# A change to a kernel

A Trainium2 kernel in raw Bass. Each change is traced through the code before it is run; then its result is given, and at the end why.

## The inputs

From the reference program:

~~~python
kernel_name = 'mk_sandwich_d2_jaxref_r8_893c63'
~~~

The reference program's inputs, by name, type and shape:

~~~text
L0_attn_x: float32 [4, 512, 256]
L0_attn_A_log: float32 [256, 16]
L0_attn_D: float32 [256]
L0_attn_W_xproj: float32 [96, 256]
L0_attn_W_dt: float32 [256, 64]
L0_attn_b_dt: float32 [256]
L0_ffn_gamma: float32 [256]
L0_ffn_beta: float32 [256]
L0_ffn_weight: float32 [256, 256]
L0_ffn_bias: float32 [256]
L0_ffn_alpha: float32 [256]
L1_attn_W_delta: float32 [256, 128]
L1_attn_W_dt: float32 [128, 256]
L1_attn_b_dt: float32 [256]
L1_attn_W_B: float32 [256, 16]
L1_attn_W_C: float32 [256, 16]
L1_attn_A_log: float32 [256, 16]
L1_attn_D: float32 [256]
L1_ffn_gate_w: float32 [16, 256]
L1_ffn_w1: float32 [16, 176, 256]
L1_ffn_w2: float32 [16, 256, 176]
L1_ffn_w3: float32 [16, 176, 256]
L1_ffn_sw1: float32 [352, 256]
L1_ffn_sw2: float32 [256, 352]
L1_ffn_sw3: float32 [352, 256]
~~~

## The kernel

This version passes the check below. Parts that the changes do not touch are left out, as marked.

~~~python
import concourse.bass as bass
from concourse import mybir
from contextlib import ExitStack
F32 = mybir.dt.float32
BF16 = mybir.dt.bfloat16
U32 = mybir.dt.uint32
ALU = mybir.AluOpType
ACT = mybir.ActivationFunctionType
AX = mybir.AxisListType
P = 128
D = 256
H = D // P
BATCH, SEQ = 4, 512
T = BATCH * SEQ
C = T // P
CQ = 4
Q = C // CQ
N = 16
RANK = (64, 128)
E = 16
ES = 18
INTER = 176
IR = INTER - P
SR = 2 * INTER - 2 * P
EPS = 1e-5
UNITS = N * H
STEPS = BATCH * N
STATE_RING, ABAR_RING, CREP_RING, V_RING, B_RING = 8, 4, 4, 4, 4
TILES = 2 * T // P + E - 1
LOADS = 4
# ... lines 31 to 33 left out
SHARED_FIRST = 13
ZERO_TILES = 2
def sandwich_kernel(nc, x, eye, a_log, d_skip, w_in, w_dt, b_dt, gamma, beta, weight, bias, alpha,
                    gate_wt, upper, counts, w13, w2, w2s, row_id, c_rows, x_sorted, y_tok, out):
    ctx = ExitStack()
    with ctx:
        def sb(name, shape, dt=F32):
            return ctx.enter_context(nc.sbuf_tensor(name, shape, dt))
        def sem(name):
            return ctx.enter_context(nc.semaphore(name))
        X = sb("residual", [P, C, D])
        tok_a = sb("tok_a", [P, C, D])
# ... lines 46 to 62 left out
        f_moe = rings[:, 0:C * D].rearrange("p (c d) -> p c d", c=C)
# ... lines 64 to 114 left out
        inv_p = [(inv_p0[0], slice(0, C // 2)), (inv_p0[1], slice(C // 2, C)), (inv_p1, slice(0, C))]
# ... lines 116 to 122 left out
        tile_ef = sb("tile_ef", [P, TILES])
        tile_e = sb("tile_e", [P, TILES], U32)
        y_k = [tok_a, w13_sb[:, 0].rearrange("p e i -> p (e i)")[:, 0:C * D].rearrange("p (c d) -> p c d", c=C)]
        st6 = sb("st6", [P, C, 6])
        mom = sb("mom", [P, C, 2])
# ... lines 128 to 135 stand in the diff
        silu = sb("silu", [P, 2, INTER])
        gated = sb("gated", [P, 2, 2 * INTER])
        gatedT = sb("gatedT", [P, 2, 4, P])
        early = w13_sb[:, :, :, :].rearrange("p h e i -> p (h e i)")
        f_tok = [early[:, 0:C * D].rearrange("p (c d) -> p c d", c=C),
# ... lines 141 to 143 left out
        bank = [ctx.enter_context(nc.psum_tensor(f"bank{i}", [P, 512], F32)) for i in range(8)]
        ysum = bank[4:6]
        ysum_of = [bank[4:6], bank[6:8]]
        work = bank[6:8]
        logits = [b[:, 0:CQ * E].rearrange("p (c e) -> p c e", c=CQ) for b in bank[2:2 + Q]]
        ld_ident, ld_ffn, ld_gate, ld_w13, ld_w2, stored = (
            sem(n) for n in ("ld_ident", "ld_ffn", "ld_gate", "ld_w13", "ld_w2", "stored"))
        ld_x = [sem(f"ld_x{q}") for q in range(Q)]
        ld_win, ld_dt, ld_ssm = ([sem(f"{n}{l}") for l in range(2)] for n in ("ld_win", "ld_dt", "ld_ssm"))
        dve_done = sem("dve_done")
        var_ready, std_ready = sem("var_ready"), sem("std_ready")
        scale_ready = sem("scale_ready")
        norm_ready = sem("norm_ready")
        tr_ready, tr_copied = sem("tr_ready"), sem("tr_copied")
        ytr_ready, ytr_copied = sem("ytr_ready"), sem("ytr_copied")
# ... lines 159 to 165 stand in the diff
        exp_ready, w_ready, err_ready, ln_ready = (
            sem(n) for n in ("exp_ready", "w_ready", "err_ready", "ln_ready"))
        dt_ready, u_ready, u0_ready = sem("dt_ready"), sem("u_ready"), sem("u0_ready")
        a_exp_ready, a_ready = sem("a_exp_ready"), sem("a_ready")
        bc_copied, btok_ready, btok_copied = sem("bc_copied"), sem("btok_ready"), sem("btok_copied")
        utr_ready, utr_copied = sem("utr_ready"), sem("utr_copied")
        c_stored = [sem(f"c_stored{q}") for q in range(Q)]
        crep_loaded = [sem(f"crep_loaded{k}") for k in range(CREP_RING)]
        v_ready, v_dve_ready = sem("v_ready"), sem("v_dve_ready")
        abar_ready, b_ready, h_ready, hc_ready = (
            sem(n) for n in ("abar_ready", "b_ready", "h_ready", "hc_ready"))
        state_free = sem("state_free")
        gT_cleared = sem("gT_cleared")
        ysum_free = sem("ysum_free")
        fsign_in, fsign_out, fwT_ready, fwT_copied = (
            sem(n) for n in ("fsign_in", "fsign_out", "fwT_ready", "fwT_copied"))
        ffn_ready = sem("ffn_ready")
        gate_ready, sm_in, sm_out = sem("gate_ready"), sem("sm_in"), sem("sm_out")
        up_ready, silu_ready, gated_ready, gT_ready, gT_copied, moe_ready, moe_copied = (
            sem(n) for n in ("up_ready", "silu_ready", "gated_ready", "gT_ready", "gT_copied", "moe_ready", "moe_copied"))
        onehot_ready, prefix_ready, slots_ready, experts_ready = (
            sem(n) for n in ("onehot_ready", "prefix_ready", "slots_ready", "experts_ready"))
        zeros_ready, sorted_zeroed, sorted_ready = sem("zeros_ready"), sem("sorted_zeroed"), sem("sorted_ready")
        x_loaded = [sem(f"x_loaded{k}") for k in range(LOADS)]
        y_stored = [sem(f"y_stored{k}") for k in range(LOADS)]
        xt_ready, xt_copied, tup_ready, tsilu_ready, tgated_ready, tgT_ready, tgT_copied, ty_ready, ty_copied = (
            sem(n) for n in ("xt_ready", "xt_copied", "tup_ready", "tsilu_ready", "tgated_ready", "tgT_ready",
                             "tgT_copied", "ty_ready", "ty_copied"))
        y_loaded = [sem(f"y_loaded{q}") for q in range(Q)]
        inverse_in, inverse_ready, rows_ready = sem("inverse_in"), sem("inverse_ready"), sem("rows_ready")
        out_ready = sem("out_ready")
# ... lines 197 to 204 stand in the diff
        def y_bank(q, j):
            return ysum_of[0][j] if q == 0 else bank[j]
        def norm_of(name, l):
            return {"y_add": (f_tok[l - 1], f_tok[l - 1], y_normed), "f_norm": (tok_a, X, g_normed),
                    "r_add": (f_tok[0], f_tok[0], r_normed), "m_norm": (f_moe, f_moe, m_normed)}[name]
        block = ctx.enter_context(nc.Block())
        @block.sync
        def _(sp):
            def load_x(q):
                g = slice(q * CQ, (q + 1) * CQ)
                sp.dma_start(X[:, g, :], x.rearrange("(c p) d -> p c d", p=P)[:, g, :]).then_inc(ld_x[q], 16)
# ... lines 216 to 226 left out
            for dst, src in ((gamma_sb, gamma), (beta_sb, beta), (bias_sb, bias), (alpha_sb, alpha)):
                sp.dma_start(dst[:, :], src).then_inc(ld_ffn, 16)
# ... lines 229 to 252 left out
            for s in range(STEPS):
                load_c(0, s)
                lo, hi = s * TILES // STEPS, (s + 1) * TILES // STEPS
                if hi > lo:
                    sp.dma_start(x_tiles[lo:hi].rearrange("t p d -> (t p) d"), zeros[:, :]).then_inc(sorted_zeroed, 16)
# ... lines 258 to 267 left out
            sp.dma_start(w2_last, w2s[2 * P:2 * INTER, :]).then_inc(ld_w2, 16)
# ... lines 269 to 282 left out
            for c in range(0, C, 2):
                sp.wait_ge(out_ready, c // 2 + 1)
                sp.dma_start(out.rearrange("(c p) d -> p c d", p=P)[:, c:c + 2, :], X[:, c:c + 2, :]).then_inc(stored, 16)
            sp.wait_ge(stored, 16 * C // 2)
        @block.vector
        def _(dve):
            steps = [0]
            norms = [0]
            stat_of = {}
            def done(ins, times=1):
                steps[0] += times
                return ins.then_inc(dve_done, 1)
            def settle():
                dve.wait_ge(dve_done, steps[0])
            def stat(src, q, ready=None, count=0, each=1):
                for c in range(q * CQ, (q + 1) * CQ):
# ... lines 299 to 301 left out
                    done(dve.bn_stats(st6[:, c, :], src[:, c, :]))
                settle()
                for c in range(q * CQ, (q + 1) * CQ):
                    ins = dve.bn_aggr(mom[:, c, :], st6[:, c, :])
                ins.then_inc(var_ready, 1)
                norms[0] += 1
                stat_of[q] = norms[0]
            def scale(name, q):
                g = slice(q * CQ, (q + 1) * CQ)
                dve.wait_ge(std_ready, stat_of[q])
                done(dve.reciprocal(rstd[:, g], std[:, g]))
                settle()
# ... lines 314 to 319 stand in the diff
                k = l * Q + q
                if name == "x_stat":
                    if l == 0:
                        dve.wait_ge(ld_x[q], 16)
                        stat(X, q)
                    elif l == 1:
# ... lines 326 to 333 stand in the diff
                elif name == "b_cols":
                    if q == 1:
                        b_columns(l)
                        if l == 0:
                            for i in range(2):
                                ssm_weights(i)
# ... lines 340 to 345 stand in the diff
                        dve.tensor_scalar(w_buf[:, h, t], uT[:, h, t], 1.0, None, ALU.add).then_inc(w_ready, 1)
                    for h in range(H):
                        i = k * H + h + 1
                        dve.wait_ge(w_ready, i)
                        dve.scalar_tensor_tensor(uT[:, h, t], w_buf[:, h, t], -1.0, uT[:, h, t], ALU.add,
                                                 ALU.subtract).then_inc(err_ready, 1)
                    for h in range(H):
                        dve.wait_ge(err_ready, k * H + h + 1)
                        done(dve.tensor_tensor(dtT[:, h, t], dtT[:, h, t], uT[:, h, t], ALU.subtract))
                elif name == "dt":
                    settle()
                    for h in range(H):
                        dve.wait_ge(ln_ready, k * H + h + 1)
                        dve.tensor_tensor(dtT[:, h, t], dtT[:, h, t], w_buf[:, h, t], ALU.add).then_inc(dt_ready, 1)
# ... lines 360 to 365 stand in the diff
                elif name == "y_stat":
                    stat(f_tok[l - 1], q, ytr_copied, ((l - 1) * Q + q) * 2, 2)
                elif name == "y_add":
                    scale(name, q)
                elif name == "f_stat":
                    stat(X, q, y_added, q * CQ)
                elif name == "f_norm":
                    scale(name, q)
                elif name == "f_mm":
                    for h in range(H):
                        dve.wait_ge(ffn_ready, q * H + h + 1)
                        dve.tensor_scalar(feat_a[:, h, t], bank[4 + h][:, :], bias_sb[:, h:h + 1], alpha_sb[:, h:h + 1],
                                          ALU.add, ALU.mult).then_inc(scaled, 1)
                elif name == "r_stat":
# ... lines 380 to 405 stand in the diff
                    if q == 0:
                        dve.wait_ge(ld_gate, 64)
                    for k in range(2):
                        done(dve.tensor_tensor(onehot[k][:, g, :], iota_e.unsqueeze(1).to_broadcast([P, CQ, E]),
                                               top2[:, g, k:k + 1].to_broadcast([P, CQ, E]), ALU.is_equal))
                    settle()
                    dve.tensor_tensor(picked[:, g, :], onehot[0][:, g, :], onehot[1][:, g, :], ALU.add).then_inc(onehot_ready, 1)
            def ssm_weights(l):
                dve.wait_ge(ld_ssm[l], 32)
                dve.wait_ge(a_exp_ready, l + 1)
                dve.tensor_scalar(a_sb[l][:, :, :], a_sb[l][:, :, :], -1.0, None, ALU.mult).then_inc(a_ready, 1)
            def b_columns(l):
                dve.wait_ge(btok_ready, l + 1)
                dve.tensor_copy(b_tok[:, :, :], bank[0][:, :].rearrange("p (c k) -> p c k", c=C)[:, :, 0:N])\
                   .then_inc(btok_copied, 1)
            def input_part(l, s):
# ... lines 422 to 425 left out
                dve.tensor_scalar(v_ring[:, s % V_RING, CQ - 1, :], tok_a[:, c, :], b_tok[:, c, n:n + 1], None, ALU.mult)\
                   .then_inc(v_dve_ready, 1)
            def y_out(l, b):
                dve.wait_ge(state_free, l * BATCH * UNITS + (b + 1) * UNITS)
                for h in range(H):
                    t = slice(b * SEQ, (b + 1) * SEQ)
                    dve.scalar_tensor_tensor(yT[:, h, t], feat_a[:, h, t], dskip_sb[l][:, h:h + 1], ysum_of[b % 2][h][:, :],
                                             ALU.mult, ALU.add).then_inc(ysum_free, 1)
            def scan(l):
# ... lines 435 to 441 left out
                for s in range(STEPS):
                    for h in range(H):
# ... lines 444 to 448 left out
                        dve.tensor_tensor_scan(state[:, u % STATE_RING, :], abar[:, u % ABAR_RING, :], bank[u % B_RING][:, :],
                                               0.0, ALU.mult, ALU.add).then_inc(h_ready, 1)
# ... lines 451 to 454 left out
            def ffn_weights():
# ... lines 456 to 458 left out
                for h in range(H):
                    done(dve.bn_stats(st6[:, C - H + h, :], fw_sb[:, h, :]))
                settle()
                for h in range(H):
                    done(dve.bn_aggr(mom[:, C - H + h, :], st6[:, C - H + h, :]))
                settle()
                for h in range(H):
                    ins = dve.tensor_scalar(fw_sb[:, h, :], fw_sb[:, h, :], mom[:, C - H + h, 0:1], None, ALU.subtract)
                ins.then_inc(fsign_in, 1)
# ... lines 468 to 470 left out
            dve.memset(eps_sb[:, :], EPS)
            dve.memset(eps2_sb[:, :], EPS * EPS)
            for name, q in in_turn(into_ssm, range(Q)):
                stage(name, q, 0)
            scan(0)
# ... lines 476 to 490 stand in the diff
            settle()
            done(dve.tensor_tensor_scan(chunk_end.rearrange("p e c -> p (e c)"), not_first,
                                        chunk_count.rearrange("p e c -> p (e c)"), 0.0, ALU.mult, ALU.add))
            shared_gates(2)
            settle()
            done(dve.tensor_tensor(more_rows, chunk_end[:, :, C - 1:C].to_broadcast([P, E, E]),
                                   iota_rows.unsqueeze(1).to_broadcast([P, E, E]), ALU.is_gt))
            settle()
            done(dve.tensor_reduce(tiles_e[:, :], more_rows, AX.X, ALU.add))
            done(dve.tensor_tensor(chunk_end, chunk_end, chunk_count, ALU.subtract))
            settle()
            done(dve.tensor_tensor_scan(tile_end[:, :], ones[:, 0:E], tiles_e[:, :], 0.0, ALU.mult, ALU.add))
            settle()
            done(dve.tensor_tensor(row0[:, :], tile_end[:, :], tiles_e[:, :], ALU.subtract))
            settle()
            done(dve.tensor_scalar(row0[:, :], row0[:, :], float(P), None, ALU.mult))
            settle()
            done(dve.tensor_tensor(chunk_end, chunk_end, row0[:, :].unsqueeze(2).to_broadcast([P, E, C]), ALU.add))
            settle()
            done(dve.tensor_tensor(slot, work[0][:, 0:C * E].rearrange("p (c e) -> p c e", c=C),
# ... lines 511 to 534 left out
            for k in range(2):
# ... lines 536 to 543 left out
                dve.tensor_tensor(inv_tile[:, k, :, 0:TILES], inv_tile[:, k, :, TILES:],
                                  iota_block[:, k, :].unsqueeze(2).to_broadcast([P, C, TILES]), ALU.mult).then_inc(inverse_in, 1)
                dve.wait_ge(inverse_in, 2 * k + 1)
                dve.tensor_scalar(inv_tile[:, k, :, TILES:], inv_tile[:, k, :, TILES:], row_sb[:, 0:1], None,
                                  ALU.mult).then_inc(inverse_in, 1)
                shared_gates(2)
            def token_rows():
# ... lines 551 to 556 left out
                dve.tensor_tensor(dest[:, :], inv_sb[:, :], spare_sb[:, :], ALU.add).then_inc(rows_ready, 1)
            done(dve.tensor_scalar(spare_sb[:, :], iota_tile, float(P), row_sb[:, 0:1], ALU.mult, ALU.add))
            shared_gates(2 * INVERSE_AT + 2 - shared_done[0])
            token_rows()
            def tile_in(at, i):
                dve.wait_ge(xt_ready, at(i + 1))
                dve.tensor_copy(tile_xT[:, i % 2].rearrange("p h t -> p (h t)"), work[i % 2][:, 0:D]).then_inc(xt_copied, 1)
            def tile_gate(at, i):
                dve.wait_ge(tsilu_ready, at(i + 1))
                dve.tensor_tensor(gated[:, i % 2, 0:INTER], silu[:, i % 2, :], bank[i % 2][:, INTER:2 * INTER],
                                  ALU.mult).then_inc(tgated_ready, 1)
# ... lines 568 to 570 left out
                dve.wait_ge(ty_ready, at(i + 1))
                dve.tensor_copy(tile_y[:, i % LOADS, :], ysum[i % 2][:, 0:D]).then_inc(ty_copied, 1)
            def tile_step(at, i):
                if i >= 0:
                    tile_gate(at, i)
                if i + 2 < TILES:
# ... lines 577 to 587 stand in the diff
                    for j in range(CQ + 1):
                        for k, c in ((0, q * CQ + j), (1, q * CQ + j - 1)):
                            if not 0 <= c - q * CQ < CQ:
                                continue
                            if k == 0:
# ... lines 593 to 599 stand in the diff
                    stat(f_moe, q)
                elif name == "m_norm":
                    scale(name, q)
                else:
                    for c in range(q * CQ, (q + 1) * CQ, 2):
                        dve.wait_ge(m_normed, c + 2)
                        dve.tensor_tensor(X[:, c:c + 2, :], X[:, c:c + 2, :], f_moe[:, c:c + 2, :], ALU.add).then_inc(out_ready, 1)
        @block.scalar
        def _(act):
            roots, norms = [0], [0]
            def root(q, twice=False):
                g = slice(q * CQ, (q + 1) * CQ)
                roots[0] += 1
                act.wait_ge(var_ready, roots[0])
                act.activation(std[:, g], mom[:, g, 1], ACT.Sqrt, bias=eps2_sb[:, 0:1] if twice else eps_sb[:, 0:1],
                               scale=1.0 + EPS if twice else 1.0).then_inc(std_ready, 1)
            def normalise(name, q, l):
                norms[0] += 1
                act.wait_ge(scale_ready, norms[0])
                dst, src, signal = norm_of(name, l)
# ... lines 620 to 625 stand in the diff
                k = l * Q + q
                if name in ("x_stat", "y_stat", "f_stat", "r_stat", "m_stat"):
                    root(q, name == "f_stat")
                elif name in ("y_add", "f_norm", "r_add", "m_norm"):
                    normalise(name, q, l)
                elif name == "turn":
                    for h in range(H):
                        act.wait_ge(tr_ready, k * H + h + 1)
                        act.activation(feat_a[:, h, t], work[h][:, :], ACT.Copy).then_inc(tr_copied, 1)
                elif name == "proj":
                    act.wait_ge(proj_ready, 2 * k + 1 - Q if l else k + 1)
                    r = RANK[1] if l else RANK[0] + 2 * N
                    act.activation(dtpT[0:r, t], bank[0][0:r, :], ACT.Copy).then_inc(proj_copied, 1)
                    if l:
                        act.wait_ge(proj_ready, 2 * k + 2 - Q)
                        act.activation(bcT[:, t], bank[1][0:2 * N, :], ACT.Copy).then_inc(bc_copied, 1)
                elif name == "b_cols":
                    if l == 0 and q == 0:
                        for i in range(2):
                            act.wait_ge(ld_ssm[i], 32)
                            act.activation(a_sb[i][:, :, :], a_sb[i][:, :, :], ACT.Exp).then_inc(a_exp_ready, 1)
                elif name == "pre":
# ... lines 648 to 655 left out
                    for h in range(H):
                        act.wait_ge(pre_used, k * H + h + 1)
                        act.activation(uT[:, h, t], uT[:, h, t], ACT.Exp, scale=-1.0).then_inc(exp_ready, 1)
# ... lines 659 to 666 left out
                elif name == "u_turn":
                    if l == 0 and q == Q - 1:
                        act.wait_ge(fwT_ready, 1)
                        act.activation(fw_signT[:, :, :], bank[1][:, 0:D].bitcast(BF16).rearrange("p (h d) -> p h d", h=H),
                                       ACT.Copy).then_inc(fwT_copied, 1)
                    for j in range(2):
                        act.wait_ge(utr_ready, k * 2 + j + 1)
                        act.activation(tok_a[:, q * CQ + 2 * j:q * CQ + 2 * j + 2, :],
                                       bank[4 + j][:, :].rearrange("p (c d) -> p c d", c=2), ACT.Copy).then_inc(utr_copied, 1)
                elif name == "y_turn":
                    for j in range(2):
                        act.wait_ge(ytr_ready, ((l - 1) * Q + q) * 2 + j + 1)
                        act.activation(f_tok[l - 1][:, q * CQ + 2 * j:q * CQ + 2 * j + 2, :],
                                       y_bank(q, j)[:, :].rearrange("p (c d) -> p c d", c=2), ACT.Copy).then_inc(ytr_copied, 1)
                elif name == "f_turn":
                    if q == 0:
                        act.wait_ge(ld_ffn, 80)
                    for h in range(H):
                        act.wait_ge(ftr_ready, q * H + h + 1)
# ... lines 686 to 693 stand in the diff
                        act.activation(f_tok[0][:, q * CQ + 2 * j:q * CQ + 2 * j + 2, :],
                                       bank[j][:, :].rearrange("p (c d) -> p c d", c=2), ACT.Copy).then_inc(ftok_copied, 1)
            def scan(l):
                base = l * BATCH * UNITS
                def input_part(s):
# ... lines 699 to 701 left out
                    for j in range(CQ - (s % 2 == 0)):
                        c = b * CQ + j
                        ins = act.activation(v_ring[:, s % V_RING, j, :], tok_a[:, c, :], ACT.Copy, scale=b_tok[:, c, n:n + 1])
                    ins.then_inc(v_ready, 1)
                def decay(s):
                    b, n = s // N, s % N
                    for h in range(H):
# ... lines 709 to 711 left out
                        act.activation(abar[:, u % ABAR_RING, :], dtT[:, h, b * SEQ:(b + 1) * SEQ], ACT.Exp,
                                       scale=a_sb[l][:, h, n:n + 1]).then_inc(abar_ready, 1)
# ... lines 714 to 723 left out
                    if s + AHEAD < STEPS:
                        input_part(s + AHEAD)
            for name, q in in_turn(into_ssm, range(Q)):
                stage(name, q, 0)
            scan(0)
# ... lines 729 to 742 stand in the diff
                        act.activation(gatedT[:, k, 0:2, :], bank[2 + k][:, 0:2 * P].rearrange("p (a b) -> p a b", a=2), ACT.Copy)
                        act.activation(gatedT[0:SR, k, 2, :], bank[2 + k][0:SR, 2 * P:3 * P], ACT.Copy).then_inc(gT_copied, 1)
# ... lines 745 to 750 stand in the diff
            def tile_step(at, i):
                if 0 <= i + 1 < TILES:
                    act.wait_ge(tup_ready, at(i + 2))
                    act.activation(silu[:, (i + 1) % 2, :], bank[(i + 1) % 2][:, 0:INTER], ACT.Silu).then_inc(tsilu_ready, 1)
                if i >= 0:
                    act.wait_ge(tgT_ready, at(i + 1))
                    turned_out(i % 2).then_inc(tgT_copied, 1)
# ... lines 758 to 765 stand in the diff
            def product(l):
                base = l * BATCH * UNITS
                for u in range(BATCH * UNITS):
                    k = u // H
                    if u % H == 0:
# ... lines 771 to 773 left out
                    pool.tensor_tensor(s, s, crep[:, k % CREP_RING, :], ALU.mult).then_inc(hc_ready, 1)
            def stage(name, q, l):
                g = slice(q * CQ, (q + 1) * CQ)
                if name in ("y_add", "r_add"):
                    f, f_normed, x_added = (f_tok[l - 1], y_normed, y_added) if name == "y_add" else (f_tok[0], r_normed, r_added)
                    for c in range(q * CQ, (q + 1) * CQ):
                        n = ((l - 1) * C if name == "y_add" else 0) + c + 1
                        pool.wait_ge(f_normed, n)
                        pool.tensor_tensor(X[:, c, :], X[:, c, :], f[:, c, :], ALU.add).then_inc(x_added, 1)
                elif name == "dt":
                    k = l * Q + q
                    t = slice(q * SEQ, (q + 1) * SEQ)
                    pool.wait_ge(dt_ready, (k + 1) * H)
                    pool.tensor_tensor(uT[:, H - 1, t], dtT[:, H - 1, t], feat_a[:, H - 1, t], ALU.mult).then_inc(u_ready, 1)
            pool.memset(gatedT[:, :, :, :], 0.0).then_inc(gT_cleared, 1)
            for name, q in in_turn(into_ssm, range(Q)):
                stage(name, q, 0)
            product(0)
# ... lines 792 to 803 stand in the diff
            for i in range(TILES):
                pool.wait_ge(ty_copied, i + 1)
                pool.indirect_dma_start(out=y_tok, out_offset=bass.IndirectOffsetOnAxis(ap=dest[:, i:i + 1], axis=0),
                                        in_=tile_y[:, i % LOADS, :], in_offset=None).then_inc(y_stored[i % LOADS], 16)
        @block.tensor
        def _(pe):
            def stage(name, q, l):
# ... lines 811 to 822 stand in the diff
                    r = RANK[l]
                    if q == 0:
                        pe.wait_ge(ld_win[l], 16)
                        if l:
                            pe.wait_ge(ftok_copied, Q * 2)
# ... lines 828 to 832 left out
                    for j, (lo, hi) in enumerate([(0, r), (r, r + 2 * N)] if l else [(0, r + 2 * N)]):
                        for h in range(H):
                            ins = pe.matmul(bank[j][0:hi - lo, :], win_sb[l][:, h, lo:hi], feat_a[:, h, t],
                                            start=h == 0, stop=h == H - 1)
                        ins.then_inc(proj_ready, 1)
# ... lines 838 to 853 left out
                elif name == "gate":
# ... lines 855 to 857 left out
                    for j in range(CQ):
                        c = q * CQ + j
                        for h in range(H):
                            ins = pe.matmul(logits[q][:, j, :], feat_a[:, h, c * P:(c + 1) * P], gatew_sb[:, h, :],
                                            start=h == 0, stop=h == H - 1)
                    ins.then_inc(gate_ready, 1)
                elif name == "u_turn":
                    pe.wait_ge(u0_ready, k + 1)
                    pe.wait_ge(u_ready, k + 1)
                    for j in range(2):
                        if q:
                            pe.wait_ge(utr_copied, (k - 1) * 2 + j + 1)
                        for i in range(2):
                            c = q * CQ + 2 * j + i
                            for h in range(H):
                                ins = pe.transpose(bank[4 + j][:, (i * H + h) * P:(i * H + h + 1) * P],
                                                   uT[:, h, c * P:(c + 1) * P], ident[:, :])
                        ins.then_inc(utr_ready, 1)
                elif name == "y_turn":
# ... lines 877 to 883 left out
                    for j in range(2):
                        for i in range(2):
                            c = q * CQ + 2 * j + i
                            for h in range(H):
                                ins = pe.transpose(y_bank(q, j)[:, (i * H + h) * P:(i * H + h + 1) * P],
                                                   yT[:, h, c * P:(c + 1) * P], ident[:, :])
                        ins.then_inc(ytr_ready, 1)
                elif name == "f_turn":
                    pe.wait_ge(g_normed, (q + 1) * CQ)
                    if q:
                        pe.wait_ge(ftr_copied, q * H)
                    for h in range(H):
                        for j in range(CQ):
                            ins = pe.transpose(bank[2 + h][:, j * P:(j + 1) * P], tok_a[:, q * CQ + j, h * P:(h + 1) * P],
                                               ident[:, :])
                        ins.then_inc(ftr_ready, 1)
                elif name == "f_mm":
# ... lines 901 to 903 left out
                    for i in range(H):
                        for h in range(H):
                            ins = pe.matmul(bank[4 + i][:, :], fw_signT[:, h, i * P:(i + 1) * P], a_signT[:, h, t],
                                            start=h == 0, stop=h == H - 1)
                        ins.then_inc(ffn_ready, 1)
                elif name == "f_back":
                    pe.wait_ge(scaled, (q + 1) * H)
                    pe.wait_ge(ytr_copied if q == 0 else ftok_copied, Q * 2 if q == 0 else q * 2)
                    for j in range(2):
                        for i in range(2):
                            c = q * CQ + 2 * j + i
                            for h in range(H):
                                ins = pe.transpose(bank[j][:, (i * H + h) * P:(i * H + h + 1) * P],
                                                   feat_a[:, h, c * P:(c + 1) * P], ident[:, :])
                        ins.then_inc(ftok_ready, 1)
            def scan(l):
                base = l * BATCH * UNITS
                def inputs(u):
# ... lines 922 to 928 left out
                    for j in range(CQ):
                        ins = pe.transpose(bank[u % B_RING][:, j * P:(j + 1) * P], v_ring[:, s % V_RING, j, h * P:(h + 1) * P],
                                           ident[:, :])
                    ins.then_inc(b_ready, 1)
# ... lines 933 to 952 left out
            def weight_turns():
                pe.wait_ge(fsign_out, 1)
                for i in range(H):
                    for h in range(H):
                        o = bank[1][:, 0:D].bitcast(BF16)[:, i * D + h * P:i * D + (h + 1) * P]
                        ins = pe.transpose(o, fw_sign[:, h, i * P:(i + 1) * P], ident_bf[:, :])
                ins.then_inc(fwT_ready, 1)
            def b_columns(l):
                pe.wait_ge(bc_copied if l else proj_copied, Q)
                lo = 0 if l else RANK[0]
                for c in range(C):
                    ins = pe.transpose(bank[0][:, c * 2 * N:(c + 1) * 2 * N], bc_rows[l][:, c * P:(c + 1) * P],
                                       ident[lo:lo + 2 * N, lo:lo + 2 * N])
                ins.then_inc(btok_ready, 1)
            pe.wait_ge(ld_ident, 16)
            for name, q in in_turn(into_ssm, range(Q)):
                stage(name, q, 0)
            scan(0)
            for name, q in in_turn(out_of_ssm + ffn + into_ssm, range(Q)):
# ... lines 972 to 978 stand in the diff
                for h in range(H):
                    ins = pe.matmul(bank[k][:, 0:2 * INTER], xT[h], w13_sb[:, h, e, :], start=h == 0, stop=h == H - 1)
                return ins
            def turn(k):
                pe.transpose(bank[2 + k][:, 0:P], gated[:, k, 0:P], ident[:, :])
                return pe.transpose(bank[2 + k][0:IR, P:2 * P], gated[:, k, P:INTER], ident[:, :])
            def down(o, e, k, first, last):
                pe.matmul(ysum[o][:, 0:D], gatedT[:, k, 0, :], w2a[:, e, :], start=first, stop=False)
                return pe.matmul(ysum[o][:, 0:D], gatedT[:, k, 3, :], w2b[:, e, :], start=False, stop=last)
            def expert_rows():
                pe.wait_ge(onehot_ready, Q)
                flat = picked.rearrange("p c e -> p (c e)")
                pe.matmul(work[0][:, 0:C * E], upper_sb[:, :], flat, start=True, stop=True)
                pe.matmul(work[1][:, 0:C * E], ones[:, :], flat, start=True, stop=True).then_inc(prefix_ready, 1)
            def inverse():
                pe.wait_ge(inverse_in, 4)
                for k in range(2):
                    for c in range(C):
                        ins = pe.matmul(work[1][:, 0:2 * TILES], (inv_p1[:, c, :] if k else inv_p0[c // (C // 2)][:, c % (C // 2), :]), inv_tile[:, k, c, :],
                                        start=k == 0 and c == 0, stop=k == 1 and c == C - 1)
                ins.then_inc(inverse_ready, 1)
            def shared(lo, hi):
                for c in range(lo, hi + 2):
                    if c == INVERSE_AT + 1 and lo == 0:
                        inverse()
                    if c < hi:
                        for g in range(2):
                            if c:
                                pe.wait_ge(gated_ready, 2 * c - 1 + g)
# ... lines 1008 to 1010 left out
                    if lo <= c - 1 < hi:
                        k = (c - 1) % 2
                        pe.wait_ge(gated_ready, 2 * c)
                        for a in range(3):
                            m = P if a < 2 else SR
                            ins = pe.transpose(bank[2 + k][0:m, a * P:(a + 1) * P], gated[:, k, a * P:a * P + m], ident[:, :])
                        ins.then_inc(gT_ready, 1)
# ... lines 1018 to 1028 left out
            def tile_step(at, i):
                if 0 <= i + 1 < TILES:
                    pe.reg_load(expert_reg[(i + 1) % LOADS], tile_e[0:1, at.slice(i + 1)])
                if i + 2 < TILES:
                    j = i + 2
                    pe.wait_ge(x_loaded[j % LOADS], at.loaded(j))
                    for h in range(H):
                        if h and i >= 3:
                            pe.wait_ge(ty_copied, at(i - 2))
                        ins = pe.transpose(work[j % 2][:, h * P:(h + 1) * P], tile_x[:, j % LOADS, h * P:(h + 1) * P], ident[:, :])
                    ins.then_inc(xt_ready, 1)
# ... lines 1040 to 1042 left out
                if i >= 0:
                    pe.wait_ge(tgated_ready, at(i + 1))
                    turn(i % 2).then_inc(tgT_ready, 1)
# ... lines 1046 to 1055 left out
            pe.wait_ge(moe_copied, SHARED_FIRST)
# ... lines 1057 to 1062 left out
def in_turn(stages, batches=range(Q - 1, -1, -1)):
    for step in range(len(stages) + Q - 1):
        for q in batches:
            if 0 <= step - q < len(stages):
                yield stages[step - q], q
class Tile:
# ... lines 1069 to 1078 left out
    def slice(self, i):
        return slice(i, i + 1) if self.m is None else bass.ds(self.m * LOADS + i, 1)
# ... lines 1081 to 1128 left out
~~~

## The check

Each version is built for the chip and then run in the instruction-level simulator with its race detector on. The run must end, and the outputs must be finite and agree with the reference within bounds. A version can fail by a data race, a semaphore race, a deadlock, NaN or inf, wrong values, a read of memory that it has not written, or a refusal by the build. The simulator fills memory that was never written with NaN and refuses most reads of bytes that still belong to an earlier tile.

## Change 1, to the kernel above

~~~diff
--- before.py
+++ after.py
@@ -128,8 +128,10 @@
         std = sb("std", [P, C])
         rstd, shift = sb("rstd", [P, C]), sb("shift", [P, C])
         eps_sb, eps2_sb = sb("eps_sb", [P, 1]), sb("eps2_sb", [P, 1])
-        probs = sb("probs", [P, C, E])
+        gates = sb("gates", [P, C, E + 2])
+        weights = gates[:, :, E:E + 2]
         row = sb("row", [P, C])
+        mean_in, x_scale = sb("mean_in", [P, C]), sb("x_scale", [P, C])
         top8 = sb("top8", [P, C, 8])
         top8i = sb("top8i", [P, C, 8], U32)
         top2 = sb("top2", [P, C, 2])
@@ -159,7 +161,7 @@
         ftr_ready, ftr_copied = sem("ftr_ready"), sem("ftr_copied")
         y_normed, r_normed, m_normed, y_added, r_added = (
             sem(n) for n in ("y_normed", "r_normed", "m_normed", "y_added", "r_added"))
-        g_normed = sem("g_normed")
+        g_normed, x_scaled, rows_normed = sem("g_normed"), sem("x_scaled"), sem("rows_normed")
         scaled, ftok_ready, ftok_copied = sem("scaled"), sem("ftok_ready"), sem("ftok_copied")
         proj_ready, proj_copied = sem("proj_ready"), sem("proj_copied")
         pre_ready, pre_used = sem("pre_ready"), sem("pre_used")
@@ -197,8 +199,11 @@
         into_ssm = ["x_stat", "x_norm", "turn", "proj", "pre", "err", "log", "b_cols", "dt", "u_turn"]
         out_of_ssm = ["y_turn", "y_stat", "y_add"]
         ffn = ["f_stat", "f_norm", "f_turn", "f_mm", "f_back", "r_stat", "r_add"]
-        routing = ["x_stat", "x_norm", "turn", "gate", "softmax", "pick"]
-        combine = [("gates", 1), ("m_add", 0), ("gates", 2), ("m_add", 1), ("gates", C - SHARED_FIRST),
+        last = [("y_turn", 0), ("y_stat", 0), ("y_turn", 1), ("y_add", 0), ("y_stat", 1), ("y_turn", 2), ("y_add", 1),
+                ("y_turn", 3), ("y_stat", 2), ("turn", 0), ("x_stat", 0), ("y_stat", 3), ("y_add", 2), ("turn", 1),
+                ("gate", 0), ("y_add", 3), ("x_stat", 1), ("turn", 2), ("gate", 1), ("pick", 0), ("x_stat", 2), ("turn", 3),
+                ("gate", 2), ("pick", 1), ("x_stat", 3), ("gate", 3), ("pick", 2), ("pick", 3), ("x_norm", 0)]
+        combine = [("softmax", 0), ("gates", 1), ("m_add", 0), ("gates", 2), ("m_add", 1), ("gates", C - SHARED_FIRST),
                    ("m_stat", 0), ("m_stat", 1), ("m_add", 2), ("m_norm", 0), ("m_stat", 2), ("m_norm", 1),
                    ("m_add", 3), ("m_out", 0), ("m_stat", 3), ("m_norm", 2), ("m_out", 1), ("m_norm", 3),
                    ("m_out", 2), ("m_out", 3)]
@@ -314,6 +319,27 @@
                 if name != "x_norm":
                     dve.scalar_tensor_tensor(shift[:, g], mom[:, g, 0], -1.0, rstd[:, g], ALU.mult, ALU.mult)\
                        .then_inc(scale_ready, 1)
+            def x_scales(q):
+                g = slice(q * CQ, (q + 1) * CQ)
+                dve.wait_ge(std_ready, stat_of[q])
+                dve.reciprocal(x_scale[:, g], std[:, g]).then_inc(x_scaled, 1)
+            def centre(q):
+                for c in range(q * CQ, (q + 1) * CQ):
+                    done(dve.tensor_scalar(X[:, c, :], X[:, c, :], mean_in[:, c:c + 1], None, ALU.subtract))
+            def softmax():
+                done(dve.tensor_copy(weights, top8[:, :, 0:2]))
+                settle()
+                done(dve.tensor_tensor(gates[:, :, :], gates[:, :, :], top8[:, :, 0:1].to_broadcast([P, C, E + 2]), ALU.subtract))
+                settle()
+                dve.tensor_tensor(gates[:, :, :], gates[:, :, :], x_scale[:, :].unsqueeze(2).to_broadcast([P, C, E + 2]), ALU.mult)\
+                   .then_inc(sm_in, 1)
+            def softmax_sums():
+                dve.wait_ge(sm_out, 1)
+                done(dve.tensor_reduce(row[:, :], gates[:, :, 0:E], AX.X, ALU.add))
+                settle()
+                done(dve.reciprocal(row[:, :], row[:, :]))
+                settle()
+                done(dve.tensor_tensor(weights, weights, row[:, :].unsqueeze(2).to_broadcast([P, C, 2]), ALU.mult))
             def stage(name, q, l):
                 g = slice(q * CQ, (q + 1) * CQ)
                 t = slice(q * SEQ, (q + 1) * SEQ)
@@ -326,8 +352,14 @@
                         stat(X, q, r_added, q * CQ)
                     else:
                         stat(X, q, y_added, (Q + q) * CQ)
-                elif name == "x_norm":
+                        if q:
+                            x_scales(q - 1)
+                        if q == Q - 1:
+                            x_scales(q)
+                elif name == "x_norm" and l < 2:
                     scale(name, q)
+                    if l == 0:
+                        done(dve.tensor_copy(mean_in[:, g], mom[:, g, 0]))
                     for c in range(q * CQ, (q + 1) * CQ):
                         dve.tensor_scalar(tok_a[:, c, :], X[:, c, :], mom[:, c, 0:1], rstd[:, c:c + 1], ALU.subtract,
                                           ALU.mult).then_inc(norm_ready, 1)
@@ -340,6 +372,8 @@
                 elif name == "err":
                     if k == 0:
                         ffn_weights()
+                    elif k < Q - 1:
+                        centre(k - 1)
                     for h in range(H):
                         i = k * H + h + 1
                         dve.wait_ge(exp_ready, i)
@@ -360,6 +394,10 @@
                     for h in range(H - 1):
                         dve.wait_ge(dt_ready, k * H + h + 1)
                         dve.tensor_tensor(uT[:, h, t], dtT[:, h, t], feat_a[:, h, t], ALU.mult).then_inc(u0_ready, 1)
+                elif name == "u_turn":
+                    if k == Q - 1:
+                        for b in range(2, Q):
+                            centre(b)
                 elif name == "y_turn":
                     if q == 2:
                         y_out(l - 1, BATCH - 1)
@@ -380,26 +418,15 @@
                     stat(f_tok[0], q, ftok_copied, q * 2, 2)
                 elif name == "r_add":
                     scale(name, q)
-                elif name == "softmax":
+                elif name == "pick":
                     dve.wait_ge(gate_ready, q + 1)
-                    done(dve.tensor_reduce(row[:, g], logits[q], AX.X, ALU.max))
-                    settle()
-                    dve.tensor_tensor(probs[:, g, :], logits[q], row[:, g].unsqueeze(2).to_broadcast([P, CQ, E]),
-                                      ALU.subtract).then_inc(sm_in, 1)
-                elif name == "pick":
-                    dve.wait_ge(sm_out, q + 1)
-                    done(dve.tensor_reduce(row[:, g], probs[:, g, :], AX.X, ALU.add))
-                    settle()
-                    done(dve.reciprocal(row[:, g], row[:, g]))
-                    settle()
-                    done(dve.tensor_tensor(probs[:, g, :], probs[:, g, :], row[:, g].unsqueeze(2).to_broadcast([P, CQ, E]),
-                                           ALU.mult))
+                    done(dve.tensor_copy(gates[:, g, 0:E], logits[q]))
                     settle()
                     for c in range(q * CQ, (q + 1) * CQ):
-                        done(dve.max(top8[:, c, :], probs[:, c, :]))
+                        done(dve.max(top8[:, c, :], gates[:, c, 0:E]))
                     settle()
                     for c in range(q * CQ, (q + 1) * CQ):
-                        done(dve.max_index(top8i[:, c, :], top8[:, c, :], probs[:, c, :]))
+                        done(dve.max_index(top8i[:, c, :], top8[:, c, :], gates[:, c, 0:E]))
                     settle()
                     done(dve.tensor_copy(top2[:, g, :], top8i[:, g, 0:2]))
                     settle()
@@ -476,15 +503,16 @@
             for name, q in in_turn(out_of_ssm + ffn + into_ssm, range(Q)):
                 stage(name, q, 1)
             scan(1)
-            for name, q in in_turn(out_of_ssm + routing):
+            for name, q in last:
                 stage(name, q, 2)
             shared_done = [0]
             def shared_gates(n):
                 for i in range(shared_done[0], shared_done[0] + n):
                     dve.wait_ge(silu_ready, i + 1)
                     c, g = i // 2, i % 2
-                    dve.tensor_tensor(gated[:, c % 2, g * INTER:(g + 1) * INTER], silu[:, g, :], bank[g][:, INTER:2 * INTER],
-                                      ALU.mult).then_inc(gated_ready, 1)
+                    dve.wait_ge(x_scaled, c // CQ + 1)
+                    dve.scalar_tensor_tensor(gated[:, c % 2, g * INTER:(g + 1) * INTER], bank[g][:, INTER:2 * INTER],
+                                             x_scale[:, c:c + 1], silu[:, g, :], ALU.mult, ALU.mult).then_inc(gated_ready, 1)
                 shared_done[0] += n
             dve.wait_ge(prefix_ready, 1)
             done(dve.tensor_copy(chunk_count, work[1][:, 0:C * E].rearrange("p (c e) -> p e c", c=C)))
@@ -577,11 +605,17 @@
                     tile_in(at, i + 2)
                 if i >= 1:
                     tile_out(at, i - 1)
+            dve.wait_ge(rows_normed, C)
+            for c in range(C):
+                done(dve.tensor_scalar(X[:, c, :], X[:, c, :], mean_in[:, c:c + 1], None, ALU.add))
+            softmax()
             shared_gates(2 * SHARED_FIRST - shared_done[0])
             run_tiles(dve, tile_step)
             tile_out(Tile(), TILES - 1)
             for name, q in combine:
-                if name == "gates":
+                if name == "softmax":
+                    softmax_sums()
+                elif name == "gates":
                     shared_gates(2 * (SHARED_FIRST + q) - shared_done[0])
                 elif name == "m_add":
                     dve.wait_ge(moe_copied, (q + 1) * CQ)
@@ -593,7 +627,7 @@
                                 dve.wait_ge(y_loaded[q], 16 * 2)
                             else:
                                 dve.wait_ge(dve_done, steps[0] - (j < CQ))
-                            done(dve.scalar_tensor_tensor(f_moe[:, c, :], y_k[k][:, c, :], top8[:, c, k:k + 1],
+                            done(dve.scalar_tensor_tensor(f_moe[:, c, :], y_k[k][:, c, :], weights[:, c, k:k + 1],
                                                           f_moe[:, c, :], ALU.mult, ALU.add))
                     settle()
                 elif name == "m_stat":
@@ -620,6 +654,9 @@
                 for c in range(q * CQ, (q + 1) * CQ):
                     act.activation(dst[:, c, :], src[:, c, :], ACT.Identity, scale=rstd[:, c:c + 1], bias=shift[:, c:c + 1])\
                        .then_inc(signal, 1)
+            def row_norm(c):
+                act.wait_ge(x_scaled, c // CQ + 1)
+                act.activation(tok_a[:, c, :], X[:, c, :], ACT.Copy, scale=x_scale[:, c:c + 1]).then_inc(rows_normed, 1)
             def stage(name, q, l):
                 g = slice(q * CQ, (q + 1) * CQ)
                 t = slice(q * SEQ, (q + 1) * SEQ)
@@ -686,8 +723,11 @@
                         act.activation(a_signT[:, h, t], bank[2 + h][:, :], ACT.Sign, scale=gamma_sb[:, h:h + 1],
                                        bias=beta_sb[:, h:h + 1]).then_inc(ftr_copied, 1)
                 elif name == "softmax":
-                    act.wait_ge(sm_in, q + 1)
-                    act.activation(probs[:, g, :], probs[:, g, :], ACT.Exp).then_inc(sm_out, 1)
+                    act.wait_ge(sm_in, 1)
+                    act.activation(gates[:, :, :], gates[:, :, :], ACT.Exp).then_inc(sm_out, 1)
+                elif name == "x_norm" and l == 2:
+                    for c in range(q * CQ, (q + 1) * CQ):
+                        row_norm(c)
                 elif name == "f_back":
                     for j in range(2):
                         act.wait_ge(ftok_ready, q * 2 + j + 1)
@@ -729,14 +769,17 @@
             for name, q in in_turn(out_of_ssm + ffn + into_ssm, range(Q)):
                 stage(name, q, 1)
             scan(1)
-            for name, q in in_turn(out_of_ssm + routing):
+            act.preload_act_table_set("sqrt_and_others")
+            for name, q in last:
                 stage(name, q, 2)
             def shared(lo, hi):
                 for c in range(lo, hi + 2):
                     if c < hi:
                         for g in range(2):
                             act.wait_ge(up_ready, 2 * c + g + 1)
-                            act.activation(silu[:, g, :], bank[g][:, 0:INTER], ACT.Silu).then_inc(silu_ready, 1)
+                            act.wait_ge(x_scaled, c // CQ + 1)
+                            act.activation(silu[:, g, :], bank[g][:, 0:INTER], ACT.Silu, scale=x_scale[:, c:c + 1])\
+                               .then_inc(silu_ready, 1)
                     if lo <= c - 1 < hi:
                         k = (c - 1) % 2
                         act.wait_ge(gT_ready, c)
@@ -745,6 +788,9 @@
                     if c - 2 >= lo:
                         act.wait_ge(moe_ready, c - 1)
                         act.activation(f_moe[:, c - 2, :], ysum[c % 2][:, 0:D], ACT.Copy).then_inc(moe_copied, 1)
+                    if lo == 0:
+                        for r in range(CQ + 2 * c, min(CQ + 2 * c + 2, C)):
+                            row_norm(r)
             def turned_out(k):
                 act.activation(gatedT[:, k, 0, :], bank[2 + k][:, 0:P], ACT.Copy)
                 return act.activation(gatedT[0:IR, k, 3, :], bank[2 + k][0:IR, P:2 * P], ACT.Copy)
@@ -758,8 +804,9 @@
             act.wait_ge(gT_cleared, 1)
             shared(0, SHARED_FIRST)
             run_tiles(act, tile_step)
+            stage("softmax", 0, 2)
             shared(SHARED_FIRST, C)
-            for name, q in combine:
+            for name, q in combine[1:]:
                 stage(name, q, 2)
         @block.gpsimd
         def _(pool):
@@ -792,12 +839,14 @@
             for name, q in in_turn(out_of_ssm + ffn + into_ssm, range(Q)):
                 stage(name, q, 1)
             product(1)
-            for name, q in in_turn(out_of_ssm + routing):
+            for name, q in last:
                 stage(name, q, 2)
             pool.wait_ge(sorted_zeroed, 16 * TILES)
             for k in range(2):
                 pool.wait_ge(slots_ready, k + 1)
                 for c in range(C):
+                    if k == 0:
+                        pool.wait_ge(rows_normed, c + 1)
                     pool.indirect_dma_start(out=x_sorted, out_offset=bass.IndirectOffsetOnAxis(ap=slot_u[k][:, c:c + 1], axis=0),
                                             in_=tok_a[:, c, :], in_offset=None).then_inc(sorted_ready, 16)
             pool.wait_ge(rows_ready, 1)
@@ -811,12 +860,16 @@
                 t = slice(q * SEQ, (q + 1) * SEQ)
                 k = l * Q + q
                 if name == "turn":
-                    pe.wait_ge(norm_ready, (k + 1) * CQ)
+                    if l < 2:
+                        pe.wait_ge(norm_ready, (k + 1) * CQ)
+                    else:
+                        pe.wait_ge(y_added, C + (q + 1) * CQ)
+                    src = X if l == 2 else tok_a
                     if k:
                         pe.wait_ge(tr_copied, k * H)
                     for h in range(H):
                         for j in range(CQ):
-                            ins = pe.transpose(work[h][:, j * P:(j + 1) * P], tok_a[:, q * CQ + j, h * P:(h + 1) * P],
+                            ins = pe.transpose(work[h][:, j * P:(j + 1) * P], src[:, q * CQ + j, h * P:(h + 1) * P],
                                                ident[:, :])
                         ins.then_inc(tr_ready, 1)
                 elif name == "proj":
@@ -972,7 +1025,7 @@
                 if name != "y_turn" or q > 1:
                     stage(name, q, 1)
             scan(1)
-            for name, q in in_turn(out_of_ssm + routing):
+            for name, q in last:
                 if name != "y_turn" or q > 1:
                     stage(name, q, 2)
             def up(xT, e, k):
~~~

### Trace

1. The diff, in order.
 - Buffers: `probs` [P,C,E] becomes `gates` [P,C,18]; `weights` is its columns 16:18; `mean_in` and `x_scale` are new, [P,C] each.
 - Semaphores `x_scaled` and `rows_normed` are new.
 - Stage lists: `last` replaces `in_turn(out_of_ssm + routing)`; `combine` gains `("softmax", 0)`.
 - DVE: `x_scales`, `centre`, `softmax`, `softmax_sums`; `pick` copies raw logits (banks 2..5); `shared_gates` multiplies by `x_scale`; X gets `mean_in` back before `softmax()`; `m_add` reads `weights` in place of `top8`.
 - ACT: `row_norm` writes tok_a; one Exp over `gates`; Silu scaled; a table preload.
 - Pool: scatter waits on `rows_normed`. PE: `turn` at l=2 reads X.

2. Arithmetic. Is dropping the mean legal? `centre` subtracts the first-layer mean, and every residual added later is a normalised row, whose mean is zero. At l=2 the norm reduces to X * `x_scale`. Logits, silu input and gate partner are each linear in X, and each is multiplied by `x_scale` once. The positive scale keeps the top-2 order. Weights become exp(s*(l - max)) / sum, the old probability. The values agree.

3. `centre`. With l=0, err at k=1 centres batch 0, k=2 centres 1, and u_turn at k=3 centres 2 and 3; l=1 has k>=4 and does nothing. Is `mean_in` settled? For batches 0 and 1, `scale` in x_norm of the next batch settles after `done(dve.tensor_copy(mean_in...))`. For 2 and 3, "dt" begins with `settle()`. The x_norm reads of X in batch b are finished because err of b waited on `exp_ready`, which descends from `norm_ready`. Pool's later X writes wait on `y_normed`, behind DVE's settled `scale`. Closed.

4. Counters in `last`. DVE var_ready order is y0,y1,y2,x0,y3,x1,x2,x3, and ACT's `root` follows the same list. `stat_of[q]` holds the y number when y_add q runs and the x number when `x_scales(q)` runs: y_add 3 precedes x_stat 3, and x_scales(0) runs in x_stat 1. y_add order is 0,1,2,3, so `pe.wait_ge(y_added, C + (q + 1) * CQ)` gives 20, 24, 28, 32, matching Pool's issue order. No miscount.

5. Could `last` deadlock? PE runs y_turn 2, y_turn 3, turn 0, turn 1, gate 0, turn 2, gate 1, turn 3, gate 2, gate 3. turn 0 needs y_added 20; ACT's normalise for y_add 0 stands before its turn 0. turn 3 needs y_added 32; DVE issues y_add 3 before any pick. x_scales(3) needs ACT's root after turn 3, and turn 3 needs no pick beyond those issued. No cycle in the printed lines.

6. Banks. Turn writes banks 6 and 7. `y_out(l-1, 3)` reads them at DVE's y_turn 2 and produces the yT that y_turn 3 consumes, so PE is past it. Its own explicit waits are left out. Gate q writes bank 2+q, and pick reads after `gate_ready` q+1. Later `bank[2 + k]` transposes need `gated_ready`, which follows all picks and their settles. Closed.

7. `rows_normed`. ACT emits rows 0..3, then at shared iteration c rows 4+2c and 5+2c; c=0 gives 4,5; c=5 gives 14,15; later c give none. Total 16 = C. DVE's wait for C needs ACT past c=5, hence ten gates already issued. DVE has issued 2*INVERSE_AT+2 gates by then; INVERSE_AT is in left-out lines, so this rests undecided. Scatter k=0 waits c+1, before tok_a[:, c] is read.

8. `x_scale` readers. ACT waits x_scaled c//4+1 everywhere. DVE's `shared_gates` does too. `softmax()` follows the rows_normed 16 wait, which ACT reached only after x_scaled 4. Scalar_tensor_tensor has one PSUM tensor and one SBUF tensor, which VectorE may take. The builder's treatment of `preload_act_table_set` is not shown.

9. `softmax()`: copy, settle, subtract, settle, multiply to `sm_in`. ACT waits sm_in 1; DVE waits sm_out 1. Inside `softmax_sums`, reduce, reciprocal and multiply are each separated by `settle()`. The last instruction is `done(dve.tensor_tensor(weights, weights, row..., ALU.mult))`, with no settle after it.

10. Who orders that write before its first read? Next in `combine` is ("gates", 1): shared_done is 26, so gates 26 and 27 (c=13) wait silu_ready 27 and 28, and x_scaled 4. Those silus need up(13), which waits gated_ready 25 and 26, both issued before `softmax_sums`. So they say nothing about the weights multiply.

11. Then ("m_add", 0): `dve.wait_ge(moe_copied, 4)`, long since met by the first thirteen chunks. At j=0 only k=0, c=0 is valid, and the branch is `if k == 0: dve.wait_ge(y_loaded[q], 16 * 2)`. The `dve_done` wait stands only in the `else`. y_loaded's producers lie in left-out lines; the work visibly behind y, the tile outputs, is issued before `softmax_sums`. The read of `weights[:, 0, 0:1]` thus has no wait on the multiply's dve_done.

12. Does VectorE's queue order cover it? The Trainium skill states that the pipeline flush after a VectorE instruction does not make a same-engine read-after-write safe: a [P,1] statistic used as the next op's scalar operand is read stale without a semaphore. It also says one intervening op removed the stale read on silicon, and two gates stand between here. That is a timing observation, not a wait. This code itself waits in that situation: `steps[0] - (j < CQ)` waits for an instruction with one other in between, and `shared_gates(2)` is followed by `settle()` elsewhere. Previously m_add read `top8`, settled long before in pick; that cover was lost with the renamed operand.

13. Adding `mean_in` to X before m_out: later settles in m_add cover it, and `rows_normed` covers ACT's reads. No fault there.

14. Weighing: counters, banks and values hold; INVERSE_AT leaves a small deadlock doubt. The unordered write of `weights` against the first m_add read stands on every schedule, as no printed wait joins them. The forecast is a data race reported at the first `m_add`, with some chance that the detector accepts the in-order queue with intervening instructions.

Verdict before the run: it fails with a data race (chance of passing: 30 in 100).

### Result

The version failed with a data race.

~~~text
RaceCondition: Single-core race (core 0)
READ(gates) without proper synchronization with prior op WRITE(gates) which is DVE instruction #1030, but this READ is only synchronized with DVE instructions through #1029.
Prior Instruction I-2762 : DVE TensorTensor wait:S[dve_done]>=274 out=[dt.float32@gates_set+16:[[288, 128], [18, 16], [1, 2]]] in=[dt.float32@gates_set+16:[[288, 128], [18, 16], [1, 2]], dt.float32@row_set:[[16, 128], [1, 16], [0, 2]]] op=AluOpType.mult  update:S[dve_done]++1
Current Instruction I-2771 : DVE TensorScalarPtr wait:S[y_loaded0]>=32 out=[dt.float32@rings_set:[[8192, 128], [1, 256]]] in=[dt.float32@tok_a_set:[[4096, 128], [1, 256]], dt.float32@gates_set+16:[[288, 128], [1, 1]], dt.float32@rings_set:[[8192, 128], [1, 256]]] op0=AluOpType.mult reverse0=False op1=AluOpType.add reverse1=False apply_transpose=False is_tensor_scalar_addr=False is_scalar_tensor_tensor=True is_tensor_tensor_scan=False negate_second_output=False  update:S[dve_done]++1
Prior Instruction Traceback:
  File 
~~~

## Trying a fix

Steps 9 to 12 found it: WRITE(gates), DVE #1030 (I-2762), is the multiply ending `softmax_sums`; the READ (I-2771) takes `weights` in `m_add`, waits only `y_loaded0` at 32, and is synchronized through #1029. A `settle()` after the multiply covers every `m_add` read.

~~~diff
--- before.py
+++ after.py
@@ -341,4 +341,5 @@
                 settle()
                 done(dve.tensor_tensor(weights, weights, row[:, :].unsqueeze(2).to_broadcast([P, C, 2]), ALU.mult))
+                settle()
             def stage(name, q, l):
                 g = slice(q * CQ, (q + 1) * CQ)
~~~

The added wait asks `dve_done` for `steps[0]`, which counts the multiply itself, so every later read of `weights` on VectorE is ordered behind it. It adds no increment and waits only on instructions already issued, so no count shifts and no deadlock can come from it. The run already got through the scan, routing and row scaling to the first `m_add`. The remaining risk is a fault hidden in the combine stages, or in values compared only at the end. Chance of passing: 90 in 100.

The patched version passed the check.

The run confirms that the wait closes the fault, and the check found no other one behind it; the patched version was not run on a chip. It cures the race. It orders slightly more than the fault needs: the two gate products of `("gates", 1)` do not read `weights`, yet now wait for the multiply. A `settle()` just before the chunk loop of `m_add` would order the reads too and leave those products free of that wait; that form was not run.

## Why change 1 failed

The deciding rule, from the message and the Trainium skill, is that issue order on VectorE does not order a read after a write. Before the change `m_add` read `top8[:, c, k:k + 1]`, and `pick` settled after writing it.

On a chip the harm is open: the skill measured stale scalar operands for consecutive instructions and fresh ones with one instruction between, and here two gate products stand between.

The trace in hindsight. The forecast before the first run was right, and steps 9 to 12 decided it.

Step 7 left a deadlock doubt on INVERSE_AT, which is set in a left-out line. The patched version keeps those lines and ran to the end, which settles the doubt in the simulator. Step 11 rested partly on left-out producers of `y_loaded`; the message confirms that they do not cover the multiply.

To carry over. When a change makes an instruction read a freshly computed buffer in place of one settled long before, find the wait that joins the new last write to the first read, branch by branch, even when both run on VectorE.
